# A change to a kernel

A Trainium2 kernel in raw Bass. Each change is traced through the code before it is run; then its result is given, and at the end why.

## The inputs

From the reference program:

~~~python
kernel_name = 'mk_seq_preln_d2_jaxref_r8_4d438c'
~~~

The reference program's inputs, by name, type and shape:

~~~text
L0_attn_query: float32 [8, 256, 256]
L0_attn_key: float32 [2, 256, 256]
L0_attn_value: float32 [2, 256, 256]
L0_attn_Wqkv: float32 [768, 256]
L0_attn_Wproj: float32 [256, 256]
L0_attn_bproj: float32 [256]
L0_ffn_select_weight: float32 [8, 256, 8]
L0_ffn_select_mean_diff: float32 [8, 256]
L0_ffn_imp_center: float32 [8]
L0_ffn_imp_slope: float32 [8]
L0_ffn_lora_update: float32 [8, 256, 8]
L0_ffn_lora_degen: float32 [8, 256, 8]
L0_ffn_bias_w: float32 [8, 256]
L0_ffn_debias_w: float32 [8, 256]
L1_attn_Wq: float32 [16, 256, 16]
L1_attn_bq: float32 [16, 16]
L1_attn_Wk: float32 [4, 256, 16]
L1_attn_bk: float32 [4, 16]
L1_attn_Wv: float32 [4, 256, 16]
L1_attn_bv: float32 [4, 16]
L1_ffn_router_w: float32 [32, 256]
L1_ffn_expert_bias: float32 [32]
L1_ffn_gate_w: float32 [32, 128, 256]
L1_ffn_up_w: float32 [32, 128, 256]
L1_ffn_down_w: float32 [32, 256, 128]
L1_ffn_shared_gate_w: float32 [128, 256]
L1_ffn_shared_up_w: float32 [128, 256]
L1_ffn_shared_down_w: float32 [256, 128]
~~~

## The kernel

This version passes the check below. Parts that the changes do not touch are left out, as marked.

~~~python
from contextlib import ExitStack
import numpy as np
import concourse.bass as bass
from concourse import mybir
ALU = mybir.AluOpType
ACT = mybir.ActivationFunctionType
AX = mybir.AxisListType
F32 = mybir.dt.float32
BF16 = mybir.dt.bfloat16
I32 = mybir.dt.int32
U32 = mybir.dt.uint32
P = 128
SEQS, SEQ, D = 8, 256, 256
TOKENS = SEQS * SEQ
TILES = TOKENS // P
KD = D // P
HEADS, HD = 16, 16
GROUPS = 4
HALVES = 2
HT = TILES // HALVES
HS = SEQS // HALVES
HTOK = TOKENS // HALVES
CHUNK = 512
CHUNKS = HTOK // CHUNK
CT = CHUNK // P
QT = SEQ // P
VW = HD + 1
PARTS = 3
STACK = 6 * HD
ROWS = STACK + 2
Q_PARTS = (0, 0, 1, 1, 0, 2)
K_PARTS = (0, 1, 0, 1, 2, 0)
EPS = 1e-5
NSEL, SELW, LORA = 8, 8, 8
FW = NSEL * SELW + NSEL + NSEL * LORA
MW = NSEL * LORA + NSEL
EXPERTS, INNER, TOPK = 32, 128, 4
MASKED = -1.0e30
BLOCKS = -(-(TOKENS * TOPK + EXPERTS * (P - 1)) // P)
BLOCKS += BLOCKS % 2
EW = 2 * KD * INNER + D
CLAMP = 7.0
P_RING = 4
LAG = 3
JOB_BANKS = 5
# ... lines 46 to 49 left out
FFN_JOBS = 2 * CHUNKS + HT // 2 + CHUNKS + HT // 2
JOB_F = 2 * CHUNKS + HT // 2
JOB_1 = JOB_F + FFN_JOBS
TURN = 6
RING_USES = []
# ... lines 55 to 60 left out
def ring_use(layer, b, s):
    return RING_USES.index((b, s))
UNITS = (
# ... lines 64 to 66 left out
DVE_STEPS = (15, 32)
def heads_of_kv(layer, h):
    return h if layer == 0 else h // (HEADS // GROUPS)
def two_block_kernel(nc, x_in, wqkv0, wproj, bproj, wffn, debias, wdown, center, slope,
                     wqkv1, bq1, bk1, bv1, router, ebias, wexp_in, out):
    ctx = ExitStack()
    with ctx:
        def sb(name, shape, dt=F32):
            return ctx.enter_context(nc.sbuf_tensor(name, shape, dt))
        def sem(name):
            return ctx.enter_context(nc.semaphore(name))
        def cut(whole, start, size, shape=None, **axes):
            part = whole[:, start:start + size]
            return part.rearrange(shape, **axes) if shape else part
# ... lines 81 to 85 left out
        attn_w = sb("attn_w", [P, KD * (3 * D + D + D + 2 * GROUPS * HD)])
        w0 = cut(attn_w, 0, KD * 3 * D, "p (k n) -> p k n", k=KD)
        wp = cut(attn_w, KD * 3 * D, KD * D, "p (k n) -> p k n", k=KD)
        w1 = cut(attn_w, KD * 4 * D, KD * (D + 2 * GROUPS * HD), "p (k n) -> p k n", k=KD)
        xb = cut(attn_w, 0, 2 * D, "p (b d) -> p b d", b=2)
        xbT = cut(attn_w, 2 * D, 2 * D, "p (b k t) -> p b k t", b=2, k=KD)
        gu = cut(attn_w, 4 * D, 4 * INNER, "p (b g i) -> p b g i", b=2, g=2)
        ge = cut(attn_w, 6 * D, 2 * INNER, "p (b i) -> p b i", b=2)
        hid = cut(attn_w, 6 * D + 2 * INNER, 2 * INNER, "p (b i) -> p b i", b=2)
# ... lines 95 to 107 left out
        ident = sb("ident", [P, P])
# ... lines 109 to 160 left out
        sg, su, se, sh = (cut(rowbuf, i * CHUNK, CHUNK) for i in range(4))
        slots_e = cut(rowbuf, 4 * CHUNK, te, tile_expert, t=TILES)
        turned_m = sb("turned_m", [P, HTOK])
        mT = turned_m[0:MW, :]
        sco = cut(turned_m, 0, te, tile_expert, t=TILES)
        sbi = cut(turned_m, te, te, tile_expert, t=TILES)
        wr = sb("wr", [P, KD, EXPERTS])
        wsh = sb("wsh", [P, EW])
        ebb = sb("ebb", [P, EXPERTS])
        iota32 = sb("iota32", [P, EXPERTS])
        iota_b = sb("iota_b", [1, BLOCKS])
        zero = sb("zero", [P, 64])
        before = sb("before", [P, P], BF16)
# ... lines 174 to 179 left out
        cnt = [cut(wd_all, i * EXPERTS, EXPERTS) for i in range(4)]
        eb_f = wd_all[0:1, 4 * EXPERTS:4 * EXPERTS + BLOCKS]
        cnti = [cut(bpb, i * EXPERTS, EXPERTS).bitcast(I32) for i in range(2)]
        slot = cut(bpb, 2 * EXPERTS, TILES * TOPK).bitcast(U32).rearrange("p (t k) -> p t k", t=TILES)
        eb_i = sb("eb_i", [1, BLOCKS], I32)
        YG = 8
        yg = cut(arena, 0, YG * D, "p (r d) -> p r d", r=YG)
        bank = [ctx.enter_context(nc.psum_tensor(f"bank{i}", [P, 512], F32)) for i in range(8)]
        unit_bank, st_bank, pv_bank, misc = bank[0:2], bank[2:5], bank[5:7], bank[7]
        scratch = [nc.dram_tensor(f"parts_dram{n}", [CHUNKS, PARTS, c, CHUNK], BF16, kind="Internal").ap()
                   for n, c in ((0, 2 * D), (1, D + GROUPS * HD))]
        xs = nc.dram_tensor("rows_by_expert", [BLOCKS * P, D], F32, kind="Internal").ap()
        ys = nc.dram_tensor("results_by_expert", [BLOCKS * P, D], F32, kind="Internal").ap()
# ... lines 193 to 200 left out
        act_step = sem("act_step")
# ... lines 202 to 225 left out
        selected = sem("selected")
        out_done = sem("out_done")
        xs_cleared = sem("xs_cleared")
        ones_placed = sem("ones_placed")
        qkv_loaded = sem("qkv_loaded")
        pvs_ready = [sem(f"pvs_ready{n}") for n in range(2)]
        divided = [sem(f"divided{n}") for n in range(2)]
# ... lines 233 to 245 left out
        blocks_ready = sem("blocks_ready")
        scattered = sem("scattered")
        moe_step = sem("moe_step")
        sgu_ready = sem("sgu_ready")
        sgu_clipped = sem("sgu_clipped")
        sexp_ready = sem("sexp_ready")
        shid_ready = sem("shid_ready")
        sdown_ready = sem("sdown_ready")
        sdown_added = sem("sdown_added")
        xb_loaded = [sem(f"xb_loaded{i}") for i in range(2)]
        xb_turned = sem("xb_turned")
        xbT_copied = sem("xbT_copied")
        gu_ready = sem("gu_ready")
        gu_clipped = sem("gu_clipped")
        ge_ready = sem("ge_ready")
        hid_step = sem("hid_step")
        hid_ready = sem("hid_ready")
        hid_turned = sem("hid_turned")
        hidT_copied = sem("hidT_copied")
        y_ready = sem("y_ready")
        yb_copied = sem("yb_copied")
        y_stored = [sem(f"y_stored{i}") for i in range(2)]
        gathered = [sem(f"gathered{i}") for i in range(8)]
        y_added = sem("y_added")
        RING = (4, 3)
        SPLITS = (SPLIT0, SPLIT1)
        LAYER_JOBS = (JOBS0, JOBS1)
        JOB0 = (0, JOB_1)
        JOBS = (len(JOBS0), JOB_1 + len(JOBS1))
        NORMS = (1, 2)
        QK_ROWS = (2 * D, D + GROUPS * HD)
        def pair_of(b, p):
            return b // 2 if isinstance(b, int) else (b - p) // 2
        def wide(row, n):
            return row.broadcast_to([P, n])
        def halves(w):
            return w.rearrange("(k p) n -> p k n", p=P)
        CONSTANTS = 13
        WEIGHTS = [
# ... lines 285 to 292 left out
        def _(sp):
            xr = x_in.rearrange("(t p) d -> p t d", p=P)
            sp.dma_start(x[:, 0:HT, :], xr[:, 0:HT, :]).then_inc(x_loaded, 16)
            sp.dma_start(w0[:, :, :], halves(wqkv0)).then_inc(qkv_loaded, 16)
            for dst, src in WEIGHTS:
                sp.dma_start(dst, src).then_inc(weights_loaded, 16)
            sp.wait_ge(x_loaded, 16)
            sp.dma_start(x[:, HT:TILES, :], xr[:, HT:TILES, :]).then_inc(x_loaded, 16)
            sp.wait_ge(constants_made, CONSTANTS)
            for n, kv in ((0, HEADS), (1, GROUPS)):
                rows = kv * HTOK // P
                for r in range(STACK, ROWS):
                    sp.dma_start(ks[n][r:r + 1, :, :], onesb[0:rows, :]).then_inc(ones_placed, 16)
            def restack(half, n):
                kv = HEADS if n == 0 else GROUPS
                per_chunk = len(SPLITS[n]) // CHUNKS
                for c in range(CHUNKS):
                    for i in range(per_chunk):
                        j = c * per_chunk + i
                        slot = j % RING[n]
                        rows = min(P, QK_ROWS[n] - i * P)
                        sp.wait_ge(low_ready[n], half * len(SPLITS[n]) + j + 1)
                        sp.dma_start(scratch[n][c, :, i * P:i * P + rows, :].rearrange("a r t -> r a t"),
                                     parts[0:rows, slot, :, :]).then_inc(saved[n][slot], 16)
                    for slot in range(RING[n]):
                        uses = len([j for j in range(len(SPLITS[n])) if j % RING[n] == slot])
                        upto = len([j for j in range((c + 1) * per_chunk) if j % RING[n] == slot])
                        sp.wait_ge(saved[n][slot], (half * uses + upto) * 16)
                    at = slice(c * CHUNK, (c + 1) * CHUNK)
                    for blk in range(6):
                        rows = slice(blk * HD, (blk + 1) * HD)
                        sp.dma_start(qs[rows, :, at],
                                     scratch[n][c, Q_PARTS[blk], 0:D, :].rearrange("(h d) t -> d h t", d=HD)
                                     ).then_inc(stacked[n][c], 16)
                        sp.dma_start(ks[n][rows, :, at],
                                     scratch[n][c, K_PARTS[blk], D:D + kv * HD, :]
                                     .rearrange("(h d) t -> d h t", d=HD)).then_inc(stacked[n][c], 16)
            def stack_maxima(half, n):
                for b in range(HS):
                    sp.wait_ge(negT_copied[n], half * HS + b + 1)
                    for part in range(2):
                        sp.dma_start(qs[STACK + part:STACK + part + 1, :, b * SEQ:(b + 1) * SEQ],
                                     negT[part * HEADS:(part + 1) * HEADS, :]).then_inc(neg_stacked[n], 16)
            for half in range(HALVES):
                restack(half, 0)
                stack_maxima(half, 0)
            sp.dma_start(xs.rearrange("(p r) (a c) -> p (r a) c", p=P, c=64),
                         zero[:, :].unsqueeze(1).broadcast_to([P, BLOCKS * D // 64, 64])).then_inc(xs_cleared, 16)
            for half in range(HALVES):
                restack(half, 1)
                stack_maxima(half, 1)
            sp.wait_ge(divided[1], SEQS * QT)
            sp.dma_start(arena[:, 0:EXPERTS * EW].rearrange("p (e w) -> p e w", e=EXPERTS),
                         wexp_in[:, 0:EXPERTS, :]).then_inc(experts_loaded, 16)
            sp.wait_ge(scattered, TILES * TOPK * 16)
            def load_block(b, p, again):
                if again:
                    sp.wait_ge(xb_turned, b - 1)
                sp.dma_start(xb[:, p, :], xs[bass.ds(b * P, P), :]).then_inc(xb_loaded[p], 16)
            load_block(0, 0, False)
            load_block(1, 1, False)
            with sp.Fori(1, BLOCKS // 2) as i:
                load_block(2 * i, 0, True)
                load_block(2 * i + 1, 1, True)
            outr = out.rearrange("(t p) d -> p t d", p=P)
            for t in range(0, TILES, 2):
                sp.wait_ge(y_added, (t + 2) * TOPK)
                sp.dma_start(outr[:, t:t + 2, :], x[:, t:t + 2, :]).then_inc(out_done, 16)
            sp.wait_ge(out_done, TILES // 2 * 16)
        @block.gpsimd
        def _(pool):
            pool.memset(ident[:, :], 0.0).then_inc(pool_step, 1)
            pool.memset(mask_s[:, :], 0.0).then_inc(pool_step, 1)
            pool.memset(mask_t[:, :], 0.0).then_inc(pool_step, 1)
            pool.memset(before[:, :], 1.0).then_inc(pool_step, 1)
            pool.memset(onesb[:, :], 1.0).then_inc(constants_made, 1)
            pool.memset(zero[:, :], 0.0).then_inc(constants_made, 1)
            pool.iota(iota32[:, :], [[1, EXPERTS]], base=0, channel_multiplier=0,
                      allow_small_or_imprecise_dtypes=True).then_inc(constants_made, 1)
            pool.memset(ones[:, :], 1.0).then_inc(constants_made, 1)
            for n in range(2):
                pool.memset(v[n][:, :, :, HD:VW], 1.0).then_inc(constants_made, 1)
            pool.iota(iota8[:, :], [[1, NSEL]], base=0, channel_multiplier=0,
                      allow_small_or_imprecise_dtypes=True).then_inc(constants_made, 1)
            pool.wait_ge(pool_step, 4)
            pool.affine_select(out=ident[:, :], in_=ident[:, :], compare_op=ALU.not_equal, fill=1.0, base=0,
                               pattern=[[-1, P]], channel_multiplier=1).then_inc(pool_step, 1)
            pool.affine_select(out=mask_s[:, :], in_=mask_s[:, :], compare_op=ALU.is_ge, fill=MASKED, base=0,
                               pattern=[[-1, P]], channel_multiplier=1).then_inc(constants_made, 1)
            pool.affine_select(out=mask_t[:, :], in_=mask_t[:, :], compare_op=ALU.is_ge, fill=MASKED, base=0,
                               pattern=[[1, P]], channel_multiplier=-1).then_inc(constants_made, 1)
            pool.affine_select(out=before[:, :], in_=before[:, :], compare_op=ALU.is_gt, fill=0.0, base=0,
                               pattern=[[1, P]], channel_multiplier=-1).then_inc(constants_made, 1)
            pool.wait_ge(pool_step, 5)
            pool.tensor_copy(identb[:, :], ident[:, :]).then_inc(constants_made, 1)
            def low_parts(half, n):
                for j, (c, kind) in enumerate(SPLITS[n]):
                    rows = GROUPS * HD if n == 1 and kind == "K0" else P
                    slot = j % RING[n]
                    pool.wait_ge(mid_ready[n], half * len(SPLITS[n]) + j + 1)
                    if rows < P:
                        pool.wait_ge(low_ready[n], half * len(SPLITS[n]) + j)
                    pool.tensor_tensor(parts[0:rows, slot, 2, :], rest[0:rows, slot, :],
                                       parts[0:rows, slot, 1, :], ALU.subtract).then_inc(low_ready[n], 1)
            for half in range(HALVES):
                low_parts(half, 0)
                pool.wait_ge(weights_loaded, 16 * len(WEIGHTS))
                pool.wait_ge(xn_ready[0], (half + 1) * HT)
                pool.tensor_tensor(x[:, bass.ds(half * HT, HT), :], x[:, bass.ds(half * HT, HT), :],
                                   bpb[:, :].unsqueeze(1).broadcast_to([P, HT, D]), ALU.add).then_inc(bias_added, 1)
            for half in range(HALVES):
                low_parts(half, 1)
            pool.iota(iota_b[:, :], [[1, BLOCKS]], base=0, channel_multiplier=0,
                      allow_small_or_imprecise_dtypes=True).then_inc(pool_step, 1)
            pool.wait_ge(xs_cleared, 16)
            pool.wait_ge(slots_ready, 1)
            for t in range(TILES):
                for k in range(TOPK):
                    pool.indirect_dma_start(xs, bass.IndirectOffsetOnAxis(ap=slot[:, t, k:k + 1], axis=0),
                                            xn4[:, t, :], None).then_inc(scattered, 16)
            for p in range(2):
                pool.wait_ge(y_stored[p], BLOCKS // 2 * 16)
            for n in range(TILES * TOPK):
                t, k = divmod(n, TOPK)
                if n >= YG:
                    pool.wait_ge(y_added, n - YG + 1)
                pool.indirect_dma_start(yg[:, n % YG, :], None, ys,
                                        bass.IndirectOffsetOnAxis(ap=slot[:, t, k:k + 1], axis=0)
                                        ).then_inc(gathered[n % YG], 16)
        @block.scalar
        def _(act):
            def deviation(half, n, k):
                act.wait_ge(var_ready[n], half * NORMS[n] + k + 1)
                act.activation(sd[:, 0:HT], var[:, 0:HT], ACT.Sqrt).then_inc(sd_ready[n], 1)
            def split(half, n):
                count = len(SPLITS[n])
                def middle(j):
                    rows = GROUPS * HD if n == 1 and SPLITS[n][j][1] == "K0" else P
                    job = JOB0[n] + LAYER_JOBS[n].index(SPLITS[n][j])
                    act.wait_ge(job_done[n], half * JOBS[n] + job + 1)
                    act.activation(parts[0:rows, j % RING[n], 1, :], rest[0:rows, j % RING[n], :],
                                   ACT.Copy).then_inc(mid_ready[n], 1)
# ... lines 435 to 455 left out
            def copy_maxima(half, n, b):
                act.wait_ge(negT_ready[n], half * HS + b + 1)
                act.activation(negT[:, :], misc[0:2 * HEADS, 0:SEQ // 2].bitcast(BF16), ACT.Copy
                               ).then_inc(negT_copied[n], 1)
            def copy_sums(half, n, b, k):
                act.wait_ge(pv_ready[n], (half * HS + b) * HEADS + 8 * (k + 1))
                if b > 0 or half > 0:
                    act.wait_ge(turned_back[n], (half * HS + b) * QT)
                act.activation(pvs[:, 2 * k:2 * k + 2, :].rearrange("p g q -> p (g q)"), pv_bank[k][:, :], ACT.Copy
                               ).then_inc(pvs_ready[n], 1)
# ... lines 466 to 488 left out
            for half in range(HALVES):
# ... lines 490 to 495 left out
                act.wait_ge(logit_ready, half + 1)
                act.activation(sc[1][:, :, :], sc[0][:, :, :], ACT.Exp, scale=-1.0).then_inc(gate_exp_ready, 1)
                deviation(half, 1, 1)
                split(half, 1)
# ... lines 500 to 502 left out
            act.wait_ge(route_ready, 1)
            act.activation(sbi, sp1, ACT.Exp).then_inc(route_act, 1)
            act.wait_ge(route_ready, 2)
            act.activation(sp1, sbi, ACT.Ln).then_inc(route_act, 1)
            act.wait_ge(route_ready, 3)
            act.activation(sco, sbi, ACT.Sqrt).then_inc(route_act, 1)
            for c in range(TOKENS // CHUNK):
                act.wait_ge(sgu_clipped, c + 1)
                act.activation(se, sg, ACT.Exp, scale=-1.0).then_inc(sexp_ready, 1)
            def copy_xbT(b, p):
                act.wait_ge(xb_turned, b + 1)
                act.activation(xbT[:, p, :, :].rearrange("p k t -> p (k t)"), bank[p][:, 0:D], ACT.Copy
                               ).then_inc(xbT_copied, 1)
            def gate_exp(b, p):
                act.wait_ge(gu_clipped, b + 1)
                act.activation(ge[:, p, :], gu[:, p, 0, :], ACT.Exp, scale=-1.0).then_inc(ge_ready, 1)
            def store_y(b, p, again):
                act.wait_ge(y_ready, b + 1)
                if again:
                    act.wait_ge(y_stored[p], pair_of(b, p) * 16)
                act.activation(yb[:, p, :], bank[6 + p][:, 0:D], ACT.Copy).then_inc(yb_copied, 1)
                act.wait_ge(yb_copied, b + 1)
                act.dma_start(ys[bass.ds(b * P, P), :], yb[:, p, :]).then_inc(y_stored[p], 16)
            def act_step(s, p):
                copy_xbT(s, p)
                gate_exp(s - 1, 1 - p)
                store_y(s - 3, 1 - p, True)
            copy_xbT(0, 0)
            copy_xbT(1, 1)
            gate_exp(0, 0)
            copy_xbT(2, 0)
            gate_exp(1, 1)
            copy_xbT(3, 1)
            gate_exp(2, 0)
            store_y(0, 0, False)
            copy_xbT(4, 0)
            gate_exp(3, 1)
            store_y(1, 1, False)
            act_step(5, 1)
            with act.Fori(3, BLOCKS // 2) as i:
                act_step(2 * i, 0)
                act_step(2 * i + 1, 1)
            gate_exp(BLOCKS - 1, 1)
            for b in range(BLOCKS - 3, BLOCKS):
                store_y(b, b % 2, True)
        @block.tensor
        def _(pe):
            pe.wait_ge(constants_made, CONSTANTS)
            pe.wait_ge(ones_placed, 64)
            pe.wait_ge(qkv_loaded, 16)
            def transposes(half, n, job, norm, c, k):
                pe.wait_ge(xn_ready[n], half * NORMS[n] * HT + norm * HT + (c + 1) * CT)
                for t in range(CT):
                    ins = pe.transpose(bank[job % JOB_BANKS][:, t * P:(t + 1) * P],
                                       xn[:, c * CT + t, k * P:(k + 1) * P], ident[:, :])
                ins.then_inc(job_ready[n], 1)
            def bank_free(half, n, job, first):
                if job - first >= JOB_BANKS:
                    pe.wait_ge(job_done[n], half * JOBS[n] + job - JOB_BANKS + 1)
# ... lines 562 to 605 left out
            def turn_maxima(half, n, b):
                pe.wait_ge(neg_ready[n], half * HS + b + 1)
                for qt in range(QT):
                    ins = pe.transpose(misc[0:2 * HEADS, qt * P // 2:(qt + 1) * P // 2].bitcast(BF16),
                                       neg[:, qt, :, :].rearrange("p a h -> p (a h)"), identb[:, :])
                ins.then_inc(negT_ready[n], 1)
            def wait_ring(half, n, r):
                if r < 3:
                    return
                b, s = RING_USES[r - 3]
                if s < HEADS:
                    pe.wait_ge(exp_ready[n], half * HS * HEADS + b * HEADS + s + 1)
                else:
                    pe.wait_ge(divided[n], (half * HS + b) * 2 + s - HEADS + 1)
# ... lines 620 to 655 left out
            def turn_back(half, n, b):
                pe.wait_ge(pvs_ready[n], (half * HS + b + 1) * 2)
                for qt in range(QT):
                    r = ring_use(n, b, HEADS + qt)
                    wait_ring(half, n, r)
                    for grp in range(4):
                        ins = pe.transpose(st_bank[r % 3][:, grp * P:(grp + 1) * P],
                                           pvs[:, grp, qt * P:(qt + 1) * P], ident[:, :])
                    ins.then_inc(turned_back[n], 1)
# ... lines 665 to 771 left out
            def ranks():
                pe.wait_ge(chosen_ready, 1)
                all_c = chosen[:, :, :].rearrange("p t e -> p (t e)")
                for t in range(1, TILES):
                    pe.matmul(bank[7][:, t * EXPERTS:te], onesb[:, :], all_c[:, 0:te - t * EXPERTS],
                              start=(t == 1), stop=False, skip_group_check=True)
                pe.matmul(bank[7][:, :], before[:, :], all_c, start=False, stop=True, skip_group_check=True)
                for t in range(TILES):
                    ins = pe.matmul(bank[5][:, 0:EXPERTS], onesb[:, :], chosen[:, t, :],
                                    start=(t == 0), stop=(t == TILES - 1))
                ins.then_inc(ranks_ready, 1)
            def shared_up(c):
                if c >= 1:
                    pe.wait_ge(sgu_clipped, c)
                for j in range(2):
                    for k in range(KD):
                        at0 = k * 2 * INNER + j * INNER
                        ins = pe.matmul(bank[j][:, :], wsh[:, at0:at0 + INNER],
                                        xnT4[:, k, c * CHUNK:(c + 1) * CHUNK], start=(k == 0), stop=(k == KD - 1))
                ins.then_inc(sgu_ready, 1)
            def shared_down(c):
                pe.wait_ge(shid_ready, c + 1)
                for j in range(2):
                    n = 2 * c + j
                    if n >= 2:
                        pe.wait_ge(sdown_added, n - 1)
                    for t in range(2):
                        at0 = (2 * j + t) * P
                        ins = pe.matmul(bank[2 + j][:, t * D:(t + 1) * D], sh[:, at0:at0 + P],
                                        wsh[:, 2 * KD * INNER:EW], start=True, stop=True)
                    ins.then_inc(sdown_ready, 1)
# ... lines 803 to 806 left out
            pe.wait_ge(experts_loaded, 16)
            pe.wait_ge(blocks_ready, 1)
            pe.wait_ge(sdown_added, TOKENS // CHUNK * 2)
            def turn_block(b, p, again):
                pe.wait_ge(xb_loaded[p], (pair_of(b, p) + 1) * 16)
                if again:
                    pe.wait_ge(xbT_copied, b - 1)
                for k in range(KD):
                    ins = pe.transpose(bank[p][:, k * P:(k + 1) * P], xb[:, p, k * P:(k + 1) * P], ident[:, :])
                ins.then_inc(xb_turned, 1)
            def expert_of(b):
                return pe.value_load(eb_i[0:1, bass.ds(b, 1)], min_val=0, max_val=EXPERTS - 1)
            def gate_up(b, p, again):
                e = expert_of(b)
                pe.wait_ge(xbT_copied, b + 1)
                if again:
                    pe.wait_ge(gu_clipped, b - 1)
                for k in range(KD):
                    ins = pe.matmul(bank[2 + p][:, 0:2 * INNER], xbT[:, p, k, :],
                                    arena[:, bass.ds(e * EW + k * 2 * INNER, 2 * INNER)],
                                    start=(k == 0), stop=(k == KD - 1))
                ins.then_inc(gu_ready, 1)
            def turn_hidden(b, p, again):
                pe.wait_ge(hid_ready, b + 1)
                if again:
                    pe.wait_ge(hidT_copied, b - 1)
                pe.transpose(bank[4 + p][:, 0:P], hid[:, p, :], ident[:, :]).then_inc(hid_turned, 1)
            def down(b, p, again):
                e = expert_of(b)
                pe.wait_ge(hidT_copied, b + 1)
                if again:
                    pe.wait_ge(yb_copied, b - 1)
                pe.matmul(bank[6 + p][:, 0:D], hidT[:, p, :], arena[:, bass.ds(e * EW + 2 * KD * INNER, D)],
                          start=True, stop=True).then_inc(y_ready, 1)
            def pe_step(s, p):
                turn_block(s, p, True)
                gate_up(s - 1, 1 - p, True)
                turn_hidden(s - 2, p, True)
                down(s - 3, 1 - p, True)
            for s in range(6):
                turn_block(s, s % 2, s >= 2)
                if s >= 1:
                    gate_up(s - 1, (s - 1) % 2, s >= 3)
                if s >= 2:
                    turn_hidden(s - 2, s % 2, s >= 4)
                if s >= 3:
                    down(s - 3, (s - 3) % 2, s >= 5)
            with pe.Fori(3, BLOCKS // 2) as i:
                pe_step(2 * i, 0)
                pe_step(2 * i + 1, 1)
            for s in range(BLOCKS, BLOCKS + 3):
                if s - 1 < BLOCKS:
                    gate_up(s - 1, (s - 1) % 2, True)
                if s - 2 < BLOCKS:
                    turn_hidden(s - 2, s % 2, True)
                down(s - 3, (s - 3) % 2, True)
        @block.vector
        def _(dve):
            for qt in range(2):
# ... lines 866 to 868 left out
            def step(half, n, ins):
                steps[0] += 1
                ins.then_inc(dve_step[n], 1)
                dve.wait_ge(dve_step[n], half * DVE_STEPS[n] + steps[0])
            def norm(half, n, k):
# ... lines 874 to 878 left out
                step(half, n, ins)
                dve.tensor_scalar(var[:, 0:HT], mv[:, 0:HT, 1], EPS, None, ALU.add).then_inc(var_ready[n], 1)
                dve.wait_ge(sd_ready[n], half * NORMS[n] + k + 1)
                step(half, n, dve.reciprocal(rstd[:, 0:HT], sd[:, 0:HT]))
                for t in range(HT):
                    dve.tensor_scalar(xn[:, t, :], x[:, half * HT + t, :], mv[:, t, 0:1], rstd[:, t:t + 1],
                                      ALU.subtract, ALU.mult).then_inc(xn_ready[n], 1)
            def turn_copy(half, n, job, c, k):
                dve.wait_ge(job_ready[n], half * JOBS[n] + job + 1)
                dve.tensor_copy(xnT[:, k, c * CHUNK:(c + 1) * CHUNK], bank[job % JOB_BANKS][:, :]
                                ).then_inc(job_done[n], 1)
# ... lines 890 to 924 left out
            def unit(half, n, b, u):
                qt, h0, nh, nk = UNITS[n][u]
                i = b * len(UNITS[n]) + u
                dve.wait_ge(unit_ready[n], half * HS * len(UNITS[n]) + i + 1)
                dve.tensor_reduce(mx[:, qt, h0:h0 + nh],
                                  unit_bank[i % 2][:, 0:nh * nk].rearrange("p (h k) -> p h k", h=nh),
                                  AX.X, ALU.max).then_inc(unit_done[n], 1)
            def minus_maxima(half, n, b):
                dve.wait_ge(unit_done[n], (half * HS + b + 1) * len(UNITS[n]))
                step(half, n, dve.tensor_scalar(neg[:, :, 0, :], mx[:, :, :], -1.0, None, ALU.mult))
                dve.scalar_tensor_tensor(out=neg[:, :, 1, :], in0=mx[:, :, :], scalar=-1.0, in1=neg[:, :, 0, :],
                                         op0=ALU.mult, op1=ALU.subtract).then_inc(neg_ready[n], 1)
# ... lines 937 to 973 left out
            def add_pairs(half, job):
                for i in range(HT // 2):
                    dve.wait_ge(job_ready[1], half * JOBS[1] + job + 1)
                    xb = x[:, bass.ds(half * HT + 2 * i, 2), :]
                    dve.tensor_tensor(xb, xb, bank[job % JOB_BANKS][:, :].rearrange("p (t d) -> p t d", t=2),
                                      ALU.add).then_inc(job_done[1], 1)
                    job += 1
                dve.wait_ge(job_done[1], half * JOBS[1] + job)
            def out_project(half):
                dve.wait_ge(bias_added, HALVES)
                dve.wait_ge(divided[0], SEQS * QT)
                dve.tensor_copy(xn[:, :, :], ctx0[:, bass.ds(half * HS, HS), :, :, :]
                                .rearrange("p s q h d -> p (s q) (h d)")).then_inc(rows_moved, 1)
                for c in range(CHUNKS):
                    for k in range(KD):
                        turn_copy(half, 1, c * KD + k, c, k)
                add_pairs(half, CHUNKS * KD)
# ... lines 991 to 1006 left out
                def row(t):
                    return t[:, :].unsqueeze(2).broadcast_to(wide)
                def col(t):
                    return t[:, :].unsqueeze(1).broadcast_to(wide)
# ... lines 1011 to 1079 left out
            def then(ins):
                moe_steps[0] += 1
                ins.then_inc(moe_step, 1)
                dve.wait_ge(moe_step, moe_steps[0])
# ... lines 1084 to 1155 left out
                then(dve.tensor_tensor(over, cnt[2][0:1, :].unsqueeze(1).broadcast_to(be),
                                       iota_b[:, rows].unsqueeze(2).broadcast_to(be), ALU.is_le))
                then(dve.tensor_reduce(eb_f[:, rows], over, AX.X, ALU.add))
            dve.tensor_scalar(eb_i[:, :], eb_f[:, :], float(EXPERTS - 1), None, ALU.min).then_inc(blocks_ready, 1)
            for c in range(TOKENS // CHUNK):
                dve.wait_ge(sgu_ready, c + 1)
                if c:
                    dve.wait_ge(sexp_ready, c)
                dve.tensor_scalar(sg, bank[0][:, :], CLAMP, -CLAMP, ALU.min, ALU.max)
                dve.tensor_scalar(su, bank[1][:, :], CLAMP, -CLAMP, ALU.min, ALU.max).then_inc(sgu_clipped, 1)
                dve.wait_ge(sgu_clipped, c + 1)
                then(dve.tensor_tensor(su, sg, su, ALU.mult))
                dve.wait_ge(sexp_ready, c + 1)
                then(dve.tensor_scalar(se, se, 1.0, None, ALU.add))
                then(dve.reciprocal(se, se))
                dve.tensor_tensor(sh, su, se, ALU.mult).then_inc(shid_ready, 1)
                for j in range(2):
                    dve.wait_ge(sdown_ready, 2 * c + j + 1)
                    xt = x[:, c * CT + 2 * j:c * CT + 2 * j + 2, :]
                    dve.tensor_tensor(xt, xt, bank[2 + j][:, :].rearrange("p (t d) -> p t d", t=2), ALU.add
                                      ).then_inc(sdown_added, 1)
            def clip(b, p):
                dve.wait_ge(gu_ready, b + 1)
                dve.tensor_scalar(gu[:, p, :, :].rearrange("p g i -> p (g i)"), bank[2 + p][:, 0:2 * INNER],
                                  CLAMP, -CLAMP, ALU.min, ALU.max).then_inc(gu_clipped, 1)
            def hidden(b, p):
                dve.wait_ge(ge_ready, b + 1)
                dve.tensor_tensor(gu[:, p, 1, :], gu[:, p, 0, :], gu[:, p, 1, :], ALU.mult)
                dve.tensor_scalar(ge[:, p, :], ge[:, p, :], 1.0, None, ALU.add).then_inc(hid_step, 1)
                dve.wait_ge(hid_step, 2 * b + 1)
                dve.reciprocal(ge[:, p, :], ge[:, p, :]).then_inc(hid_step, 1)
                dve.wait_ge(hid_step, 2 * b + 2)
                dve.tensor_tensor(hid[:, p, :], gu[:, p, 1, :], ge[:, p, :], ALU.mult).then_inc(hid_ready, 1)
            def copy_hidden(b, p):
                dve.wait_ge(hid_turned, b + 1)
                dve.tensor_copy(hidT[:, p, :], bank[4 + p][:, 0:P]).then_inc(hidT_copied, 1)
            def dve_step_moe(s, p):
                clip(s - 1, 1 - p)
                hidden(s - 1, 1 - p)
                copy_hidden(s - 2, p)
            clip(0, 0)
            hidden(0, 0)
            for s in range(2, 6):
                dve_step_moe(s, s % 2)
            with dve.Fori(3, BLOCKS // 2) as i:
                dve_step_moe(2 * i, 0)
                dve_step_moe(2 * i + 1, 1)
            dve_step_moe(BLOCKS, 0)
            copy_hidden(BLOCKS - 1, 1)
            for n in range(TILES * TOPK):
                t, k = divmod(n, TOPK)
                dve.wait_ge(gathered[n % YG], (n // YG + 1) * 16)
                if k:
                    dve.wait_ge(y_added, n)
                dve.scalar_tensor_tensor(out=x[:, t, :], in0=yg[:, n % YG, :], scalar=pk[1][:, t, k:k + 1],
                                         in1=x[:, t, :], op0=ALU.mult, op1=ALU.add).then_inc(y_added, 1)
_SHAPES = "inputs as laid out below"
def _layout(i):
    a = {n: np.asarray(v) for n, v in i.items()}
    qkv = a["L0_attn_Wqkv"].reshape(HEADS, 3, HD, D).transpose(3, 1, 0, 2).reshape(D, 3 * D)
    def flat(w):
        return w.transpose(1, 0, 2).reshape(w.shape[1], -1)
    ffn = np.concatenate([flat(a["L0_ffn_select_weight"]), a["L0_ffn_select_mean_diff"].T,
                          flat(a["L0_ffn_lora_update"])], axis=1)
    down = np.concatenate([a["L0_ffn_lora_degen"].transpose(0, 2, 1).reshape(NSEL * LORA, D), a["L0_ffn_bias_w"]])
    qkv1 = np.concatenate([flat(a["L1_attn_Wq"]), flat(a["L1_attn_Wk"]), flat(a["L1_attn_Wv"])], axis=1)
    def halves(w):
        return w.reshape(w.shape[0], INNER, KD, P).transpose(0, 3, 2, 1)
# ... lines 1224 to 1226 left out
    gu = np.concatenate([halves(gate), halves(up)], axis=3).reshape(EXPERTS + 1, P, 2 * KD * INNER)
# ... lines 1228 to 1233 left out
def kernel(**inputs):
# ... lines 1235 to 1238 left out
    for n, a in enumerate(_layout(inputs)):
        a = np.ascontiguousarray(a)
        arrays[f"in_{n}"] = a
        args.append(nc.dram_tensor(f"in_{n}", a.shape, mybir.dt.from_np(a.dtype), kind="ExternalInput").ap())
    args.append(nc.dram_tensor("out", (TOKENS, D), F32, kind="ExternalOutput").ap())
# ... lines 1244 to 1248 left out
~~~

## The check

Each version is built for the chip and then run in the instruction-level simulator with its race detector on. The run must end, and the outputs must be finite and agree with the reference within bounds. A version can fail by a data race, a semaphore race, a deadlock, NaN or inf, wrong values, a read of memory that it has not written, or a refusal by the build. The simulator fills memory that was never written with NaN and refuses most reads of bytes that still belong to an earlier tile.

## Change 1, to the kernel above

~~~diff
--- before.py
+++ after.py
@@ -37,7 +37,8 @@
 EXPERTS, INNER, TOPK = 32, 128, 4
 MASKED = -1.0e30
 BLOCKS = -(-(TOKENS * TOPK + EXPERTS * (P - 1)) // P)
-BLOCKS += BLOCKS % 2
+BLOCKS += -BLOCKS % 4
+FEWEST = TOKENS * TOPK // P // 4
 EW = 2 * KD * INNER + D
 CLAMP = 7.0
 P_RING = 4
@@ -87,7 +88,6 @@
         w0 = cut(attn_w, 0, KD * 3 * D, "p (k n) -> p k n", k=KD)
         wp = cut(attn_w, KD * 3 * D, KD * D, "p (k n) -> p k n", k=KD)
         w1 = cut(attn_w, KD * 4 * D, KD * (D + 2 * GROUPS * HD), "p (k n) -> p k n", k=KD)
-        xb = cut(attn_w, 0, 2 * D, "p (b d) -> p b d", b=2)
         xbT = cut(attn_w, 2 * D, 2 * D, "p (b k t) -> p b k t", b=2, k=KD)
         gu = cut(attn_w, 4 * D, 4 * INNER, "p (b g i) -> p b g i", b=2, g=2)
         ge = cut(attn_w, 6 * D, 2 * INNER, "p (b i) -> p b i", b=2)
@@ -164,6 +164,7 @@
         mT = turned_m[0:MW, :]
         sco = cut(turned_m, 0, te, tile_expert, t=TILES)
         sbi = cut(turned_m, te, te, tile_expert, t=TILES)
+        xb = cut(turned_m, 0, 4 * D, "p (b d) -> p b d", b=4)
         wr = sb("wr", [P, KD, EXPERTS])
         wsh = sb("wsh", [P, EW])
         ebb = sb("ebb", [P, EXPERTS])
@@ -182,6 +183,8 @@
         cnti = [cut(bpb, i * EXPERTS, EXPERTS).bitcast(I32) for i in range(2)]
         slot = cut(bpb, 2 * EXPERTS, TILES * TOPK).bitcast(U32).rearrange("p (t k) -> p t k", t=TILES)
         eb_i = sb("eb_i", [1, BLOCKS], I32)
+        hold = sb("hold", [1, 2], F32)
+        trips_i = sb("trips_i", [1, 2], I32)
         YG = 8
         yg = cut(arena, 0, YG * D, "p (r d) -> p r d", r=YG)
         bank = [ctx.enter_context(nc.psum_tensor(f"bank{i}", [P, 512], F32)) for i in range(8)]
@@ -248,11 +251,11 @@
         moe_step = sem("moe_step")
         sgu_ready = sem("sgu_ready")
         sgu_clipped = sem("sgu_clipped")
-        sexp_ready = sem("sexp_ready")
+        stanh_ready = sem("stanh_ready")
         shid_ready = sem("shid_ready")
         sdown_ready = sem("sdown_ready")
         sdown_added = sem("sdown_added")
-        xb_loaded = [sem(f"xb_loaded{i}") for i in range(2)]
+        xb_loaded = [sem(f"xb_loaded{i}") for i in range(4)]
         xb_turned = sem("xb_turned")
         xbT_copied = sem("xbT_copied")
         gu_ready = sem("gu_ready")
@@ -264,6 +267,7 @@
         hidT_copied = sem("hidT_copied")
         y_ready = sem("y_ready")
         yb_copied = sem("yb_copied")
+        all_stored = sem("all_stored")
         y_stored = [sem(f"y_stored{i}") for i in range(2)]
         gathered = [sem(f"gathered{i}") for i in range(8)]
         y_added = sem("y_added")
@@ -276,6 +280,9 @@
         QK_ROWS = (2 * D, D + GROUPS * HD)
         def pair_of(b, p):
             return b // 2 if isinstance(b, int) else (b - p) // 2
+        def block_trips(eng):
+            eng.wait_ge(blocks_ready, 1)
+            return eng.value_load(trips_i[0:1, 1:2], min_val=0, max_val=BLOCKS // 4 - FEWEST) + FEWEST
         def wide(row, n):
             return row.broadcast_to([P, n])
         def halves(w):
@@ -345,15 +352,15 @@
             sp.dma_start(arena[:, 0:EXPERTS * EW].rearrange("p (e w) -> p e w", e=EXPERTS),
                          wexp_in[:, 0:EXPERTS, :]).then_inc(experts_loaded, 16)
             sp.wait_ge(scattered, TILES * TOPK * 16)
-            def load_block(b, p, again):
+            def load_block(b, i, p, again):
                 if again:
-                    sp.wait_ge(xb_turned, b - 1)
+                    sp.wait_ge(xb_turned, b - 3)
                 sp.dma_start(xb[:, p, :], xs[bass.ds(b * P, P), :]).then_inc(xb_loaded[p], 16)
-            load_block(0, 0, False)
-            load_block(1, 1, False)
-            with sp.Fori(1, BLOCKS // 2) as i:
-                load_block(2 * i, 0, True)
-                load_block(2 * i + 1, 1, True)
+            for b in range(8):
+                load_block(b, b // 4, b % 4, b >= 4)
+            with sp.Fori(2, block_trips(sp)) as i:
+                for j in range(4):
+                    load_block(4 * i + j, i, j, True)
             outr = out.rearrange("(t p) d -> p t d", p=P)
             for t in range(0, TILES, 2):
                 sp.wait_ge(y_added, (t + 2) * TOPK)
@@ -410,8 +417,7 @@
                 for k in range(TOPK):
                     pool.indirect_dma_start(xs, bass.IndirectOffsetOnAxis(ap=slot[:, t, k:k + 1], axis=0),
                                             xn4[:, t, :], None).then_inc(scattered, 16)
-            for p in range(2):
-                pool.wait_ge(y_stored[p], BLOCKS // 2 * 16)
+            pool.wait_ge(all_stored, 2)
             for n in range(TILES * TOPK):
                 t, k = divmod(n, TOPK)
                 if n >= YG:
@@ -508,14 +514,14 @@
             act.activation(sco, sbi, ACT.Sqrt).then_inc(route_act, 1)
             for c in range(TOKENS // CHUNK):
                 act.wait_ge(sgu_clipped, c + 1)
-                act.activation(se, sg, ACT.Exp, scale=-1.0).then_inc(sexp_ready, 1)
+                act.activation(se, sg, ACT.Tanh, scale=0.5).then_inc(stanh_ready, 1)
             def copy_xbT(b, p):
                 act.wait_ge(xb_turned, b + 1)
                 act.activation(xbT[:, p, :, :].rearrange("p k t -> p (k t)"), bank[p][:, 0:D], ACT.Copy
                                ).then_inc(xbT_copied, 1)
-            def gate_exp(b, p):
+            def gate_tanh(b, p):
                 act.wait_ge(gu_clipped, b + 1)
-                act.activation(ge[:, p, :], gu[:, p, 0, :], ACT.Exp, scale=-1.0).then_inc(ge_ready, 1)
+                act.activation(ge[:, p, :], gu[:, p, 0, :], ACT.Tanh, scale=0.5).then_inc(ge_ready, 1)
             def store_y(b, p, again):
                 act.wait_ge(y_ready, b + 1)
                 if again:
@@ -523,28 +529,22 @@
                 act.activation(yb[:, p, :], bank[6 + p][:, 0:D], ACT.Copy).then_inc(yb_copied, 1)
                 act.wait_ge(yb_copied, b + 1)
                 act.dma_start(ys[bass.ds(b * P, P), :], yb[:, p, :]).then_inc(y_stored[p], 16)
-            def act_step(s, p):
+            def act_step(s, p, first=8):
                 copy_xbT(s, p)
-                gate_exp(s - 1, 1 - p)
-                store_y(s - 3, 1 - p, True)
-            copy_xbT(0, 0)
-            copy_xbT(1, 1)
-            gate_exp(0, 0)
-            copy_xbT(2, 0)
-            gate_exp(1, 1)
-            copy_xbT(3, 1)
-            gate_exp(2, 0)
-            store_y(0, 0, False)
-            copy_xbT(4, 0)
-            gate_exp(3, 1)
-            store_y(1, 1, False)
-            act_step(5, 1)
-            with act.Fori(3, BLOCKS // 2) as i:
-                act_step(2 * i, 0)
-                act_step(2 * i + 1, 1)
-            gate_exp(BLOCKS - 1, 1)
-            for b in range(BLOCKS - 3, BLOCKS):
-                store_y(b, b % 2, True)
+                if first >= 1:
+                    gate_tanh(s - 1, 1 - p)
+                if first >= 3:
+                    store_y(s - 3, 1 - p, first >= 5)
+            for s in range(8):
+                act_step(s, s % 2, s)
+            trips = block_trips(act)
+            with act.Fori(2, trips) as i:
+                for j in range(4):
+                    act_step(4 * i + j, j % 2)
+            end = trips * 4
+            gate_tanh(end - 1, 1)
+            for j in range(3):
+                store_y(end - 3 + j, (1 + j) % 2, True)
         @block.tensor
         def _(pe):
             pe.wait_ge(constants_made, CONSTANTS)
@@ -807,12 +807,13 @@
             pe.wait_ge(experts_loaded, 16)
             pe.wait_ge(blocks_ready, 1)
             pe.wait_ge(sdown_added, TOKENS // CHUNK * 2)
-            def turn_block(b, p, again):
-                pe.wait_ge(xb_loaded[p], (pair_of(b, p) + 1) * 16)
+            def turn_block(b, i, q, again):
+                p = q % 2
+                pe.wait_ge(xb_loaded[q], (i + 1) * 16)
                 if again:
                     pe.wait_ge(xbT_copied, b - 1)
                 for k in range(KD):
-                    ins = pe.transpose(bank[p][:, k * P:(k + 1) * P], xb[:, p, k * P:(k + 1) * P], ident[:, :])
+                    ins = pe.transpose(bank[p][:, k * P:(k + 1) * P], xb[:, q, k * P:(k + 1) * P], ident[:, :])
                 ins.then_inc(xb_turned, 1)
             def expert_of(b):
                 return pe.value_load(eb_i[0:1, bass.ds(b, 1)], min_val=0, max_val=EXPERTS - 1)
@@ -838,28 +839,28 @@
                     pe.wait_ge(yb_copied, b - 1)
                 pe.matmul(bank[6 + p][:, 0:D], hidT[:, p, :], arena[:, bass.ds(e * EW + 2 * KD * INNER, D)],
                           start=True, stop=True).then_inc(y_ready, 1)
-            def pe_step(s, p):
-                turn_block(s, p, True)
-                gate_up(s - 1, 1 - p, True)
-                turn_hidden(s - 2, p, True)
-                down(s - 3, 1 - p, True)
-            for s in range(6):
-                turn_block(s, s % 2, s >= 2)
-                if s >= 1:
-                    gate_up(s - 1, (s - 1) % 2, s >= 3)
-                if s >= 2:
-                    turn_hidden(s - 2, s % 2, s >= 4)
-                if s >= 3:
-                    down(s - 3, (s - 3) % 2, s >= 5)
-            with pe.Fori(3, BLOCKS // 2) as i:
-                pe_step(2 * i, 0)
-                pe_step(2 * i + 1, 1)
-            for s in range(BLOCKS, BLOCKS + 3):
-                if s - 1 < BLOCKS:
-                    gate_up(s - 1, (s - 1) % 2, True)
-                if s - 2 < BLOCKS:
-                    turn_hidden(s - 2, s % 2, True)
-                down(s - 3, (s - 3) % 2, True)
+            def pe_step(s, i, q, first=8):
+                p = q % 2
+                turn_block(s, i, q, first >= 2)
+                if first >= 1:
+                    gate_up(s - 1, 1 - p, first >= 3)
+                if first >= 2:
+                    turn_hidden(s - 2, p, first >= 4)
+                if first >= 3:
+                    down(s - 3, 1 - p, first >= 5)
+            for s in range(8):
+                pe_step(s, s // 4, s % 4, s)
+            trips = block_trips(pe)
+            with pe.Fori(2, trips) as i:
+                for j in range(4):
+                    pe_step(4 * i + j, i, j)
+            end = trips * 4
+            gate_up(end - 1, 1, True)
+            turn_hidden(end - 2, 0, True)
+            down(end - 3, 1, True)
+            turn_hidden(end - 1, 1, True)
+            down(end - 2, 0, True)
+            down(end - 1, 1, True)
         @block.vector
         def _(dve):
             for qt in range(2):
@@ -1156,19 +1157,20 @@
                 then(dve.tensor_tensor(over, cnt[2][0:1, :].unsqueeze(1).broadcast_to(be),
                                        iota_b[:, rows].unsqueeze(2).broadcast_to(be), ALU.is_le))
                 then(dve.tensor_reduce(eb_f[:, rows], over, AX.X, ALU.add))
+            then(dve.tensor_scalar(trips_i[:, 0:1], cnt[2][0:1, EXPERTS - 1:EXPERTS], float(3 - 4 * FEWEST), None, ALU.add))
+            then(dve.tensor_scalar(trips_i[:, 1:2], trips_i[:, 0:1], 2, None, ALU.logical_shift_right))
             dve.tensor_scalar(eb_i[:, :], eb_f[:, :], float(EXPERTS - 1), None, ALU.min).then_inc(blocks_ready, 1)
             for c in range(TOKENS // CHUNK):
                 dve.wait_ge(sgu_ready, c + 1)
                 if c:
-                    dve.wait_ge(sexp_ready, c)
+                    dve.wait_ge(stanh_ready, c)
                 dve.tensor_scalar(sg, bank[0][:, :], CLAMP, -CLAMP, ALU.min, ALU.max)
                 dve.tensor_scalar(su, bank[1][:, :], CLAMP, -CLAMP, ALU.min, ALU.max).then_inc(sgu_clipped, 1)
                 dve.wait_ge(sgu_clipped, c + 1)
-                then(dve.tensor_tensor(su, sg, su, ALU.mult))
-                dve.wait_ge(sexp_ready, c + 1)
-                then(dve.tensor_scalar(se, se, 1.0, None, ALU.add))
-                then(dve.reciprocal(se, se))
-                dve.tensor_tensor(sh, su, se, ALU.mult).then_inc(shid_ready, 1)
+                then(dve.scalar_tensor_tensor(out=su, in0=sg, scalar=0.5, in1=su, op0=ALU.mult, op1=ALU.mult))
+                dve.wait_ge(stanh_ready, c + 1)
+                dve.scalar_tensor_tensor(out=sh, in0=se, scalar=1.0, in1=su, op0=ALU.add, op1=ALU.mult
+                                         ).then_inc(shid_ready, 1)
                 for j in range(2):
                     dve.wait_ge(sdown_ready, 2 * c + j + 1)
                     xt = x[:, c * CT + 2 * j:c * CT + 2 * j + 2, :]
@@ -1179,29 +1181,32 @@
                 dve.tensor_scalar(gu[:, p, :, :].rearrange("p g i -> p (g i)"), bank[2 + p][:, 0:2 * INNER],
                                   CLAMP, -CLAMP, ALU.min, ALU.max).then_inc(gu_clipped, 1)
             def hidden(b, p):
+                dve.scalar_tensor_tensor(out=gu[:, p, 1, :], in0=gu[:, p, 0, :], scalar=0.5, in1=gu[:, p, 1, :],
+                                         op0=ALU.mult, op1=ALU.mult).then_inc(hid_step, 1)
+                dve.wait_ge(hid_step, b + 1)
                 dve.wait_ge(ge_ready, b + 1)
-                dve.tensor_tensor(gu[:, p, 1, :], gu[:, p, 0, :], gu[:, p, 1, :], ALU.mult)
-                dve.tensor_scalar(ge[:, p, :], ge[:, p, :], 1.0, None, ALU.add).then_inc(hid_step, 1)
-                dve.wait_ge(hid_step, 2 * b + 1)
-                dve.reciprocal(ge[:, p, :], ge[:, p, :]).then_inc(hid_step, 1)
-                dve.wait_ge(hid_step, 2 * b + 2)
-                dve.tensor_tensor(hid[:, p, :], gu[:, p, 1, :], ge[:, p, :], ALU.mult).then_inc(hid_ready, 1)
+                dve.scalar_tensor_tensor(out=hid[:, p, :], in0=ge[:, p, :], scalar=1.0, in1=gu[:, p, 1, :],
+                                         op0=ALU.add, op1=ALU.mult).then_inc(hid_ready, 1)
             def copy_hidden(b, p):
                 dve.wait_ge(hid_turned, b + 1)
                 dve.tensor_copy(hidT[:, p, :], bank[4 + p][:, 0:P]).then_inc(hidT_copied, 1)
-            def dve_step_moe(s, p):
+            def dve_step_moe(s, p, first=8):
                 clip(s - 1, 1 - p)
+                if first >= 2:
+                    copy_hidden(s - 2, p)
                 hidden(s - 1, 1 - p)
-                copy_hidden(s - 2, p)
-            clip(0, 0)
-            hidden(0, 0)
-            for s in range(2, 6):
-                dve_step_moe(s, s % 2)
-            with dve.Fori(3, BLOCKS // 2) as i:
-                dve_step_moe(2 * i, 0)
-                dve_step_moe(2 * i + 1, 1)
-            dve_step_moe(BLOCKS, 0)
-            copy_hidden(BLOCKS - 1, 1)
+            for s in range(1, 8):
+                dve_step_moe(s, s % 2, s)
+            trips = block_trips(dve)
+            with dve.Fori(2, trips) as i:
+                for j in range(4):
+                    dve_step_moe(4 * i + j, j % 2)
+            end = trips * 4
+            dve_step_moe(end, 0)
+            copy_hidden(end - 1, 1)
+            for p in range(2):
+                dve.wait_ge(y_stored[p], trips * 32)
+                dve.tensor_copy(hold[:, p:p + 1], zero[0:1, 0:1]).then_inc(all_stored, 1)
             for n in range(TILES * TOPK):
                 t, k = divmod(n, TOPK)
                 dve.wait_ge(gathered[n % YG], (n // YG + 1) * 16)
~~~

### Trace

**Step 1. Inventory, in diff order.**
- `BLOCKS` rounding changes to a multiple of 4, and `FEWEST` is new.
- `xb` moves from `attn_w` to `turned_m`, with 4 slots.
- `hold` and `trips_i` are new SBUF tensors.
- Semaphores: `stanh_ready` replaces `sexp_ready`, `xb_loaded` grows to 4, `all_stored` is new.
- `block_trips` is a loop bound loaded at run time.
- SP: `load_block` uses 4 slots and a run-time trip count.
- Pool waits on `all_stored` instead of `y_stored`.
- ACT: `Tanh` with scale 0.5 replaces `Exp`; the prologue is 8 steps and the epilogue is indexed by `end`.
- PE: `turn_block` separates slot `q` from bank `p`; prologue and epilogue are rewritten.
- DVE: computes `trips_i`, has a new shared-expert formula, a new `hidden`, `copy_hidden` moved ahead of `hidden`, and `hold` copies at the end.

**Step 2. Constants and trip count.** TOKENS*TOPK = 8192 and EXPERTS*127 = 4064, so the ceiling of 12256/128 is 96. `-96 % 4` is 0, so BLOCKS stays 96. FEWEST = 8192//128//4 = 16. `cnt[2]` is compared with block numbers through `is_le`, which makes it a running end in blocks, so its last column is the total, between 64 and 96. A total of 64 gives (64+3-64)>>2 = 0 and 16 trips. A total of 96 gives 35>>2 = 8 and 24 trips, equal to `max_val`. Four times the trips covers the total in each case. Both `trips_i` writes go through `then`, and `blocks_ready` comes after them. The last `end - 1` is 95, inside `eb_i`.

**Step 3. Does the 4-slot ring hold?** Block 4 goes to slot 0 after `xb_turned >= 1`, so block 0 has been read. Block 8 waits for 5, so block 4 has been read. Block 95 waits for 92, so block 91 has been read. PE waits `xb_loaded[q] >= (i+1)*16`: block 8 is i = 2, value 48, the third load of slot 0. The view takes 4*256 = 1024 columns, exactly HTOK.

**Step 4. Do the router values still live in `turned_m`?** `sco` and `sbi` fill columns 0 to 1023. The first load follows `sp.wait_ge(scattered, ...)`, and the scatter follows `slots_ready`. Whether DVE still reads `sco` after raising `slots_ready` is in left-out lines, so nothing is rested on it.

**Step 5. PE.** At s = 2, `turn_block` waits `xbT_copied >= 1`, which frees bank 0. At s = 3, `gate_up(2)` waits `gu_clipped >= 1`. At s = 5, `down(2)` waits `yb_copied >= 1`. A middle step s = 9 turns slot 1 into bank 1 after `xbT_copied >= 8`. The epilogue finishes end-1 in `gate_up`, end-2 and end-1 in `turn_hidden`, and end-3 to end-1 in `down`; with pe_step(end-1) before it, every block is served once and in order.

**Step 6. ACT.** `copy_xbT(s)` overwrites the slot of block s-2. It waits for `turn_block(s)`, which PE issues after `gate_up(s-2)`, and the Trainium skill's TensorE page says matmuls complete in program order. `store_y(end-3)` has p = 1, end-2 has p = 0, end-1 has p = 1, which matches parity. With 16 trips, `pair_of(61, 1)` is 30 earlier stores.

**Step 7. Tail.** Each parity stores 2*trips blocks, that is 32*trips increments, matching the DVE wait. The two `hold` copies then raise `all_stored` to 2. `zero` was written before `constants_made`, which PE waited for before feeding any `y_ready`. Gathered rows lie below the total, so skipped blocks of `ys` are not addressed.

**Step 8. Shared expert.** Since sigmoid(g) = (1 + tanh(g/2))/2, the product su = 0.5*g*u times (tanh + 1) is the same function. `dve.wait_ge(sgu_clipped, c + 1)` precedes the read of `sg` and `su`. `then` closes the write of `su`, and `stanh_ready` closes `se`. This part is ordered.

**Step 9. Is the routed `hidden` ordered in the same way?** The old body opened with `dve.wait_ge(ge_ready, b + 1)`. ACT raises `ge_ready` only after `act.wait_ge(gu_clipped, b + 1)`, so that wait also proved the clip had finished. The new body opens with `scalar_tensor_tensor(out=gu[:, p, 1, :], in0=gu[:, p, 0, :], ..., in1=gu[:, p, 1, :])`, and the `ge_ready` wait comes after it.

Trace s = 1 with first = 1. `clip(0, 0)` waits `gu_ready >= 1`, writes all of `gu[:, 0]` and increments `gu_clipped`. `copy_hidden` is skipped because first < 2. `hidden(0, 0)` then at once reads `gu[:, 0, 0, :]` and `gu[:, 0, 1, :]`, and writes the second. No wait stands between these two DVE instructions.

**Step 10. Does in-order issue close it?** The Trainium skill's VectorE page says that the DRAIN does not make a same-engine read after write safe and that a tail of the previous output can be read stale without a semaphore. The code treats DVE that way too, through `step`, `then` and the `sgu_clipped` wait of step 8. Nothing here plays that part.

**Step 11. Do later steps gain an order from `copy_hidden`?** At s = 2, `clip(1, 1)` is followed by `dve.wait_ge(hid_turned, 1)`. That count comes from PE's `turn_hidden(0)`, which waits for `hid_ready >= 1`, raised before `clip(1)`. It says nothing of `gu_clipped` reaching 2. In the loop, s = 8 waits `hid_turned >= 7`, which likewise depends on `hidden(6)` and not on `clip(7)`. The copy in between may hide stale data on silicon, but no semaphore orders the pair. At s = 1 even that copy is absent.

**Step 12. Rest of `hidden`.** `hid_step >= b + 1` orders the product before the final multiply, and `ge_ready` orders the tanh. ACT reads `gu[:, p, 0, :]` while DVE writes only `gu[:, p, 1, :]`, so these are disjoint.

**Step 13. Weighing.** Trip counts, rings, parities and tail agree. Left-out readers of `sco` and the builder's handling of more loaded registers stay as smaller risks. The certain gap is `clip` to `hidden` on `gu`, met at block 0 on every schedule. The expected failure is a race report between these two DVE accesses.

Verdict before the run: it fails with a data race (chance of passing: 8 in 100).

### Result

The version failed with a data race.

~~~text
RaceCondition: Single-core race (core 0)
READ(attn_w) without proper synchronization with prior op WRITE(attn_w) which is DVE instruction #845, but this READ is only synchronized with DVE instructions through #844.
Prior Instruction I-8434 : DVE TensorScalarPtr wait:S[gu_ready]>=1 out=[dt.float32@attn_w_set+1024:[[2816, 128], [1, 256]]] in=[dt.float32@bank2_set:[[512, 128], [1, 256]], 7, -7] op0=AluOpType.min reverse0=False op1=AluOpType.max reverse1=False apply_transpose=False is_tensor_scalar_addr=False is_scalar_tensor_tensor=False is_tensor_tensor_scan=False negate_second_output=False  update:S[gu_clipped]++1
Current Instruction I-8435 : DVE TensorScalarPtr out=[dt.float32@attn_w_set+1152:[[2816, 128], [1, 128]]] in=[dt.float32@attn_w_set+1024:[[2816, 128], [1, 128]], 0.5, dt.float32@attn_w_set+1152:[[2816, 128], [1, 128]]] op0=AluOpType.mult reverse0=False op1=AluOpType.mult reverse1=False apply_transpose=False is_tensor_scalar_addr=False is_scalar_tensor_tensor=True is_tensor_tensor_scan=False negate_second_output=False  update:S[hid_step]++1
~~~

## Trying a fix

Step 9 found it: DVE instruction #845 is the `clip` write at `attn_w` offset 1024, 256 wide; the current one is the first read in `hidden`, at 1024 and 1152, synchronized only through #844. The product needs a `gu_clipped` wait before it, independent of `ge_ready`.

~~~diff
--- before.py
+++ after.py
@@ -1182,4 +1182,5 @@
                                   CLAMP, -CLAMP, ALU.min, ALU.max).then_inc(gu_clipped, 1)
             def hidden(b, p):
+                dve.wait_ge(gu_clipped, b + 1)
                 dve.scalar_tensor_tensor(out=gu[:, p, 1, :], in0=gu[:, p, 0, :], scalar=0.5, in1=gu[:, p, 1, :],
                                          op0=ALU.mult, op1=ALU.mult).then_inc(hid_step, 1)
~~~

Count b + 1 is raised by the completed clip of block b, and no later clip is issued before the wait, so both inputs of the product are ordered. The clip already precedes the wait in DVE order, so it adds no deadlock, and the product can still precede the tanh. What remains is risk that the first fault hid: left-out readers of `sco` under the moved `xb`, and the run-time trip counts. These weigh moderately. Chance of passing: 83 in 100.

The patched version passed the check.

The run confirms that the `gu_clipped` wait closes the reported pair and that no second fault shows in the simulator; the patched version was not run on a chip. The patch cures the fault with the order the product needs. It gives up no part of the change: the product still need not wait for `ge_ready`. Putting the `ge_ready` wait back in front would also order the pair, but would hold the product back until the tanh completes.

## Why change 1 failed

The rule that decides is in the Trainium skill's VectorE page: issue order and the DRAIN do not make a same-engine read after write safe. Before the change the opening `ge_ready` wait protected the product, because ACT raises that count only after its own wait on `gu_clipped`.

Harm on a chip is unclear. The stale reads measured there were of a `[P,1]` scalar and of a tail of about 32 bf16 columns. Here the two reads start 256 and 128 fp32 columns before the end of the write, and from `dve_step_moe(2, 0)` on a `copy_hidden` stands between.

The trace in hindsight. Step 9 decided it, with step 10 supplying the rule and step 11 checking that `copy_hidden` gives no order for later blocks. Recounted: 96 blocks, 16 to 24 trips, value 48 for block 8, `32*trips` increments per parity.

Step 4 left the last reads of `sco` open. Step 2 takes the last column of `cnt[2]` for the total, and step 7 says that gathered rows lie below that total; both rest on lines not printed. The patched version keeps the new `xb` place and the trip logic, and passes, so on the checked inputs neither brought a failure in the simulator.

To carry over. When DVE work is hoisted above a wait on another engine, check whether that wait also proved DVE's own preceding write complete; if so, and the moved work reads what was written, it needs an explicit drain or another wait that proves the write complete, such as one on the writer's semaphore.
